# A change to a kernel

A Trainium2 kernel in raw Bass. Each change is traced through the code before it is run; then its result is given, and at the end why.

## The inputs

From the reference program:

~~~python
kernel_name = 'mk_sandwich_d2_jaxref_r8_005c8e'
~~~

The reference program's inputs, by name, type and shape:

~~~text
L0_attn_hidden_states: float32 [2, 1024, 512]
L0_attn_Wqkv: float32 [512, 544]
L0_attn_Wo: float32 [512, 512]
L0_ffn_gate_qweight: int32 [64, 1376]
L0_ffn_gate_scales: float32 [4, 1376]
L0_ffn_gate_qzeros: int32 [4, 172]
L0_ffn_gate_g_idx: int32 [512]
L0_ffn_up_qweight: int32 [64, 1376]
L0_ffn_up_scales: float32 [4, 1376]
L0_ffn_up_qzeros: int32 [4, 172]
L0_ffn_up_g_idx: int32 [512]
L0_ffn_down_qweight: int32 [172, 512]
L0_ffn_down_scales: float32 [10, 512]
L0_ffn_down_qzeros: int32 [10, 64]
L0_ffn_down_g_idx: int32 [1376]
L1_attn_mask: int32 [512, 512]
L1_attn_weight: float32 [512, 512]
L1_attn_bias: float32 [512]
L1_ffn_W_base: float32 [512, 512]
L1_ffn_b_base: float32 [512]
L1_ffn_enc0: float32 [32, 512]
L1_ffn_enc1: float32 [8, 512]
L1_ffn_coefs0: float32 [3, 512, 32]
L1_ffn_coefs1: float32 [3, 512, 8]
L1_ffn_mask0: bool [3, 512, 32]
L1_ffn_mask1: bool [3, 512, 8]
~~~

## The kernel

This version passes the check below. Parts that the changes do not touch are left out, as marked.

~~~python
from contextlib import ExitStack
import concourse.bass as bass
from concourse import mybir
ALU = mybir.AluOpType
ACT = mybir.ActivationFunctionType
AX = mybir.AxisListType
F32 = mybir.dt.float32
F32R = mybir.dt.float32r
BF16 = mybir.dt.bfloat16
I32 = mybir.dt.int32
U8 = mybir.dt.uint8
P = 128
B, S, D = 2, 1024, 512
NH, HD = 32, 16
DC = D // P
# ... lines 16 to 23 stand in the diff
PT_RING = 3
def hi(ap):
    return ap.bitcast(F32R)
def three_pass(pe, out, w_hi, w_lo, x_hi, x_lo, chunks):
    for c in range(chunks):
        pe.matmul(out, w_hi(c), x_hi(c), start=(c == 0), stop=False)
        pe.matmul(out, w_hi(c), x_lo(c), start=False, stop=False)
        last = pe.matmul(out, w_lo(c), x_hi(c), start=False, stop=(c == chunks - 1))
    return last
BLOCKS = [(0, qb) for qb in range(QB)] + [(1, qb) for qb in reversed(range(QB))]
NB = len(BLOCKS)
CHUNKS = [(b, hf) for b in range(B) for hf in range(2)]
NC = len(CHUNKS)
def chunk_of(i):
    b, qb = BLOCKS[i]
    return 2 * b + qb // 4
def keys_chunk(i):
    return chunk_of(i) if BLOCKS[i][0] == 0 else NC - 1
def segments(qb):
    w = (qb + 1) * P
    cut, at = [], 0
    while w - at > 512:
        cut.append((at, 512, False))
        at += 512
    if w - at == 384:
        cut.append((at, 256, False))
        at += 256
    return cut + [(at, w - at, True)]
def maxima_of(i):
    return [("p1", i, z, h) for z, (_, w, _) in enumerate(segments(BLOCKS[i][1])) for h in range(0, NH, 512 // w)]
QUAD0 = [0]
for _i in range(NB):
    QUAD0.append(QUAD0[-1] + 2 * (BLOCKS[_i][1] + 1))
QUADS = QUAD0[-1]
TILE_ENDS = [4 * q for q in QUAD0]
BLOCK_OF = [i for i in range(NB) for _ in range(QUAD0[i], QUAD0[i + 1])]
def quad_place(q):
    i = BLOCK_OF[q]
    return (i, *divmod(q - QUAD0[i], BLOCKS[i][1] + 1))
def diagonal(q):
    i, _, kb = quad_place(q)
    return kb == BLOCKS[i][1]
STEPPED = ("q", "kv", "wo")
FIRST = [("xt", 0, t) for t in range(4)] + [("q", 0, m) for m in range(4)] + [("kv", 0), ("vt", 0)]
def plan_order():
    took = {"p1": 216, "tile": 216, "pv": 1060, "xt": 400, "q": 700, "kv": 700, "vt": 400, "mt": 200, "ot": 400, "at": 400, "wo": 700}
    reads = {"pe": 280, "act": 270, "dve": 270, "pool": 200, "sp": 0}
    free = {"pe": 0, "act": 0, "dve": 0, "pool": 0, "sp": 0}
    end, order = {}, {e: [] for e in free}
    pend = {"act": [], "dve": [], "pool": [], "sp": []}
    p1 = [u for i in range(NB) for u in maxima_of(i)]
    at = {"p1": 0, "tile": 0, "pv": 0}
    bank_of, bank_free = [], {}
    chunk_work, finish_work, turn = [], [], []
    for u in FIRST:
        end["pe", u] = end["bank", u] = 0
        bank_of.append(u)
    opened = {0}
    end["stacked", -1] = 0
    def open_chunk(c):
        opened.add(c)
        pend["sp"].append((("load", c), 0))
    def known(*keys):
        t = 0
        for k in keys:
            if k not in end:
                return None
            t = max(t, end[k])
        return t
    def bank_ready():
        n = len(bank_of) - RING
        return known(("bank", bank_of[n])) if n >= 0 else 0
    def latest(*ts):
        return None if None in ts else max(ts)
    def pe_choices():
        out = []
        dve_load = free["dve"] + sum(690 for j, r in pend["dve"] if r <= free["pe"] + 300)
        act_load = free["act"] + sum(600 for j, r in pend["act"] if r <= free["pe"] + 300)
        if at["p1"] < len(p1):
            u = p1[at["p1"]]
# ... lines 104 to 130 left out
    def commit_pe(t, u):
# ... lines 132 to 157 left out
        elif kind == "tile":
# ... lines 159 to 161 left out
            if u[1] + 1 == TILE_ENDS[i + 1] and i + QSLOTS < NB:
                pend["sp"].append((("stack", i + QSLOTS), e))
# ... lines 164 to 286 left out
    for i in range(QSLOTS):
# ... lines 288 to 302 left out
                continue
        t, e, k, j = best
        pend[e].pop(k)
        commit(e, t, j)
    order["log"] = log
    return order
ORDER = plan_order()
def uses_in_order():
    begun, ended = list(FIRST), list(FIRST)
    for u in ORDER["pe"]:
        if u[0] in STEPPED:
            (begun if u[-1] == 0 else ended).append(u[:-1])
        elif u[0] not in ("tile", "pv"):
            begun.append(u)
            ended.append(u)
    return begun, ended
BEGUN, ENDED = uses_in_order()
AT = {u: n for n, u in enumerate(BEGUN)}
FULL = {u: n + 1 for n, u in enumerate(ENDED)}
def free_counts():
    out = {}
    for who, mine in (("act", ("wo",)), ("dve", ("p1", "xt", "q", "kv", "vt", "mt", "ot", "at"))):
        for u in FIRST + ORDER[who]:
            if u[0] in mine:
                out[u] = (who, sum(x[0] == who for x in out.values()) + 1)
    return out
FREED = free_counts()
def attention(nc, x_dram, wqkv, wo, ident_d, identb_d, mask_d, pos_d, krows_d, gmask_d, x1_dram, ident, identb, next_loads, next_in):
    with ExitStack() as ctx:
        def sb(name, shape, dt=F32):
            return ctx.enter_context(nc.sbuf_tensor(name, shape, dt))
        def sem(name):
            return ctx.enter_context(nc.semaphore(name))
        q_scratch = nc.dram_tensor("q_scratch", (NC, 2, 4, P // HD, HD, HALF), F32).ap()
        pos_scratch = nc.dram_tensor("pos_scratch", (QB, 4, NH, P), F32).ap()
        k_scratch = nc.dram_tensor("k_scratch", (ROWS2 - 4 * HD, S), F32).ap()
        mask = sb("mask", [P, 2, 512], BF16)
        gmask = sb("gmask", [P, 3])
        half_neg = sb("half_neg", [P, 4])
        wx = [sb(f"wx{i}", [P, DC, D + P]) for i in range(2)]
        wo_s = [sb(f"wo{i}", [P, DC, D]) for i in range(2)]
        xin = sb("xin", [P, 4, D])
        xT = [sb(f"xT{i}", [P, DC, HALF]) for i in range(2)]
        stats = sb("stats", [P, 4, 6])
        moments = sb("moments", [P, 4, 2])
        rstd = sb("rstd", [P, 4])
        kvf = sb("kvf", [P, HALF])
        khi = sb("khi", [4 * HD, HALF])
        KS = [sb(f"KS{b}", [P, S]) for b in range(B)]
        V = [sb(f"V{b}", [P, QB, 32]) for b in range(B)]
        QP = sb("QP", [P, 2, DC, HALF])
        QS = sb("QS", [P, QSLOTS, NH, P])
        mx = sb("mx", [P, 2, 3, NH])
        mparts = sb("mparts", [NH, 2, 2, P])
        PT = sb("PT", [P, PT_RING, 4, 512])
        wo_raw = PT[:, 0, :, :]
        raw = PT[:, 1:PT_RING, :, :].rearrange("p a b n -> p (a b n)")[:, 0:DC * (D + 2 * HD)].rearrange("p (c n) -> p c n", c=DC)
        OT = sb("OT", [P, 2, 512])
        rsum = sb("rsum", [P, 2, 16])
        A = sb("A", [P, D])
        aT = [sb(f"aT{i}", [P, DC, P]) for i in range(2)]
        ystats = sb("ystats", [P, 2, 6])
        ymom = sb("ymom", [P, 2, 2])
        yrstd = sb("yrstd", [P, 2])
        y = sb("y", [P, 2, D])
        xres = sb("xres", [P, 2, D])
        xout = sb("xout", [P, 2, D])
        bank = ctx.enter_context(nc.psum_tensor("bank", [P, RING, 512], F32))
        ST = ctx.enter_context(nc.psum_tensor("ST", [P, ST_RING, 512], F32))
        PO = ctx.enter_context(nc.psum_tensor("PO", [P, 512], F32))
        consts_in = sem("consts_in")
        stack_in = sem("stack_in")
        pos_in = sem("pos_in")
        k_in = sem("k_in")
        kpos_in = sem("kpos_in")
        w_in = sem("w_in")
        wo_in = sem("wo_in")
        wx_hi = sem("wx_hi")
        wx_lo = sem("wx_lo")
        wo_hi = sem("wo_hi")
# ... lines 383 to 388 stand in the diff
        bank_full = sem("bank_full")
        bank_free_dve = sem("bank_free_dve")
        bank_free_act = sem("bank_free_act")
        free_sem = {"act": bank_free_act, "dve": bank_free_dve}
        dve = sem("dve")
        ln_var = sem("ln_var")
        ln_rstd = sem("ln_rstd")
        xn_ready = sem("xn_ready")
        xt_hi_done = sem("xt_hi_done")
        q_hi_done = sem("q_hi_done")
        q_lo_done = sem("q_lo_done")
        q_out = sem("q_out")
        kv_copied = sem("kv_copied")
        ks_ready = sem("ks_ready")
        v_ready = sem("v_ready")
        qs_in = [sem(f"qs_in{i}") for i in range(QSLOTS)]
        mx_ready = sem("mx_ready")
        m_hi_done = sem("m_hi_done")
        m_lo_done = sem("m_lo_done")
        m_in = [sem(f"m_in{i}") for i in range(QSLOTS)]
        st_full = sem("st_full")
        p_done = sem("p_done")
        pv_done = sem("pv_done")
        ot_done = sem("ot_done")
        at_hi_done = sem("at_hi_done")
        y_var = sem("y_var")
        y_rstd = sem("y_rstd")
        y_ready = sem("y_ready")
        x1_ready = sem("x1_ready")
        x1_out = [sem(f"x1_out{i}") for i in range(2)]
        def at(u):
            return bank[:, AT[u] % RING, :]
        def full(eng, u):
            eng.wait_ge(bank_full, FULL[u])
        def freed(eng, u):
            who, count = FREED[u]
            eng.wait_ge(free_sem[who], count)
        def row0(i):
            return BLOCKS[i][0] * S + BLOCKS[i][1] * P
        block = ctx.enter_context(nc.Block())
        @block.sync
        def _(sp):
            def load_x(c):
                if c:
                    freed(sp, ("xt", c - 1, 3))
                sp.dma_start(xin[:, :, :], x_dram[c * HALF:(c + 1) * HALF, :].rearrange("(t p) d -> p t d", p=P)).then_inc(x_in, 16)
            load_x(0)
            for dst, src in ((ident, ident_d), (gmask, gmask_d)):
                sp.dma_start(dst[:], src).then_inc(consts_in, 16)
            sp.dma_start(raw[:, :, :], wqkv.rearrange("(c p) n -> p c n", p=P)).then_inc(w_in, 16)
            for dst, src in ((identb, identb_d), (mask, mask_d)):
                sp.dma_start(dst[:], src).then_inc(stack_in, 16)
            sp.dma_start(k_scratch, krows_d).then_inc(k_in, 16)
            sp.dma_start(pos_scratch, pos_d).then_inc(pos_in, 16)
            sp.dma_start(wo_raw, wo.rearrange("(c p) n -> p c n", p=P)).then_inc(wo_in, 16)
            sp.wait_ge(k_in, 16)
            for b in range(B):
                sp.dma_start(KS[b][4 * HD:ROWS2, :], k_scratch).then_inc(kpos_in, 16)
            sp.wait_ge(pos_in, 16)
            def q_parts_out(c, m):
                for part, ready in enumerate((q_hi_done, q_lo_done)):
                    sp.wait_ge(ready, 4 * c + m + 1)
                    sp.dma_start(q_scratch[c, part, m].rearrange("h d q -> (h d) q"), QP[:, part, m, :]).then_inc(q_out, 16)
            def stack(i):
                qb, slot, c = BLOCKS[i][1], i % QSLOTS, chunk_of(i)
                cols = slice(qb % 4 * P, qb % 4 * P + P)
# ... lines 455 to 464 stand in the diff
                    sp.wait_ge(ready, i + 1)
                    sp.dma_start(QS[ROWS1 + part:ROWS1 + part + 1, slot, :, :], mparts[:, i % 2, part, :]).then_inc(m_in[slot], 16)
            def load_res(i):
                if i >= 2:
                    sp.wait_ge(x1_ready, i - 1)
                sp.dma_start(xres[:, i % 2, :], x_dram[row0(i):row0(i) + P, :]).then_inc(res_in[i % 2], 16)
            def store_x1(i):
                sp.wait_ge(x1_ready, i + 1)
                sp.dma_start(x1_dram[row0(i):row0(i) + P, :], xout[:, i % 2, :]).then_inc(x1_out[i % 2], 16)
            for m in range(4):
                q_parts_out(0, m)
            load_res(0)
            load_res(1)
            for kind, i, *m in ORDER["sp"]:
                if kind == "stack":
                    stack(i)
                elif kind == "mdma":
                    stack_max(i)
                elif kind == "qout":
                    q_parts_out(i, *m)
                elif kind == "load":
                    load_x(i)
                elif kind == "store":
                    store_x1(i)
                    if i + 2 < NB:
                        load_res(i + 2)
            for dst, src in next_loads:
                sp.dma_start(dst, src, allow_slow_non_contiguous=True).then_inc(next_in, 16)
            for i in range(2):
                sp.wait_ge(x1_out[i], 16 * NB // 2)
            sp.wait_ge(next_in, 16 * len(next_loads))
# ... lines 496 to 501 stand in the diff
                pool.tensor_tensor(rstd[:, :], moments[:, :, 1], half_neg[:, :], ALU.pow).then_inc(ln_rstd, 1)
            def normalize(c):
                chunk_rstd(c)
                pool.wait_ge(ln_rstd, c + 1)
                for t in range(4):
                    pool.tensor_scalar(xin[:, t, :], xin[:, t, :], moments[:, t, 0:1], rstd[:, t:t + 1], ALU.subtract, ALU.mult).then_inc(xn_ready, 1)
            def finish(i):
                k = i % 2
                pool.wait_ge(y_var, i + 1)
                pool.tensor_tensor(yrstd[:, k:k + 1], ymom[:, k, 1:2], half_neg[:, 0:1], ALU.pow).then_inc(y_rstd, 1)
                pool.wait_ge(y_rstd, i + 1)
                pool.tensor_scalar(y[:, k, :], y[:, k, :], ymom[:, k, 0:1], yrstd[:, k:k + 1], ALU.subtract, ALU.mult).then_inc(y_ready, 1)
                pool.wait_ge(y_ready, i + 1)
                pool.wait_ge(res_in[k], 16 * (i // 2 + 1))
                if i >= 2:
                    pool.wait_ge(x1_out[k], 16 * (i // 2))
                pool.tensor_tensor(xout[:, k, :], y[:, k, :], xres[:, k, :], ALU.add).then_inc(x1_ready, 1)
            chunk_rstd(0)
            pool.wait_ge(wo_hi, 1)
            pool.tensor_tensor(hi(wo_s[1][:, :, :]), wo_raw, wo_s[0][:, :, :], ALU.subtract).then_inc(wo_lo, 1)
            for kind, i in ORDER["pool"]:
                if kind == "norm":
                    normalize(i)
                elif kind == "fin":
                    finish(i)
        @block.scalar
        def _(act):
            act.wait_ge(w_in, 16)
            act.activation(hi(wx[0][:, :, 0:D]), raw[:, :, 0:D], ACT.Copy).then_inc(wx_hi, 1)
            for g in range(8):
                src = raw[:, :, D + HD:D + 2 * HD] if g >= 4 else raw[:, :, D:D + HD]
                act.activation(hi(wx[0][:, :, D + g * HD:D + (g + 1) * HD]), src, ACT.Copy).then_inc(wx_hi, 1)
            def copy_out(u):
                kind = u[0]
                full(act, u)
                if kind == "xt":
                    _, c, t = u
                    act.activation(hi(xT[0][:, :, t * P:(t + 1) * P]), at(u).rearrange("p (c q) -> p c q", c=DC), ACT.Copy).then_inc(xt_hi_done, 1)
                elif kind == "q":
                    _, c, m = u
                    if c:
                        act.wait_ge(q_out, 128 * c)
                    act.activation(hi(QP[:, 0, m, :]), at(u), ACT.Copy, scale=HD ** -0.5).then_inc(q_hi_done, 1)
                elif kind == "kv":
                    act.activation(hi(khi[:, :]), at(u)[0:4 * HD, :], ACT.Copy).then_inc(kv_copied, 1)
                    act.activation(kvf[:, :], at(u), ACT.Copy).then_inc(kv_copied, 1)
                elif kind == "mt":
                    i = u[1]
                    if i >= 2:
                        act.wait_ge(m_in[(i - 2) % QSLOTS], 32 * ((i - 2) // QSLOTS + 1))
                    act.activation(hi(mparts[:, i % 2, 0, :]), at(u)[0:NH, 0:P], ACT.Copy).then_inc(m_hi_done, 1)
                elif kind == "at":
                    act.activation(hi(aT[0][:, :, :]), at(u).rearrange("p (c q) -> p c q", c=DC), ACT.Copy).then_inc(at_hi_done, 1)
                elif kind == "wo":
                    i = u[1]
                    if i >= 2:
                        act.wait_ge(x1_ready, i - 1)
                    act.activation(y[:, i % 2, :], at(u), ACT.Copy).then_inc(bank_free_act, 1)
            def exponential(n):
                quad = n // 4
                act.wait_ge(st_full, n + 1)
                if n % 4 == 0 and quad >= PT_RING:
                    act.wait_ge(pv_done, quad - PT_RING + 1)
                act.activation(PT[:, quad % PT_RING, n % 4, :], ST[:, n % ST_RING, :], ACT.Exp).then_inc(p_done, 1)
            def sums_out(i, a):
                act.wait_ge(pv_done, QUAD0[i] + (a + 1) * (BLOCKS[i][1] + 1))
                if i:
                    full(act, ("ot", i - 1, a))
                act.activation(OT[:, a, :], PO[:, :], ACT.Copy).then_inc(ot_done, 1)
            for u in FIRST[:-1]:
                copy_out(u)
            act.wait_ge(wo_in, 16)
            act.activation(hi(wo_s[0][:, :, :]), wo_raw, ACT.Copy).then_inc(wo_hi, 1)
            act.wait_ge(wo_lo, 1)
            for u in ORDER["act"]:
                if u[0] == "exp":
                    exponential(u[1])
                elif u[0] == "evac":
                    sums_out(*u[1:])
                else:
                    copy_out(u)
        @block.vector
        def _(v):
# ... lines 585 to 592 left out
            for b in range(B):
                v.memset(V[b][:, :, 0:HD], 0.0).then_inc(v_set, 1)
                v.memset(V[b][:, :, HD:HD + 1], 1.0).then_inc(v_set, 1)
                v.memset(V[b][:, :, HD + 1:32], 0.0).then_inc(v_set, 1)
# ... lines 597 to 621 left out
            def take(u):
                kind = u[0]
                if kind == "xt":
                    _, c, t = u
                    v.wait_ge(xt_hi_done, 4 * c + t + 1)
                    cols = slice(t * P, (t + 1) * P)
                    v.tensor_tensor(hi(xT[1][:, :, cols]), at(u).rearrange("p (c q) -> p c q", c=DC), xT[0][:, :, cols], ALU.subtract).then_inc(bank_free_dve, 1)
                elif kind == "q":
                    _, c, m = u
                    v.wait_ge(q_hi_done, 4 * c + m + 1)
                    v.scalar_tensor_tensor(hi(QP[:, 1, m, :]), at(u), HD ** -0.5, QP[:, 0, m, :], ALU.mult, ALU.subtract).then_inc(q_lo_done, 1)
                    v.wait_ge(q_lo_done, 4 * c + m + 1)
                    v.sem_inc(bank_free_dve, 1)
                elif kind == "kv":
# ... lines 636 to 638 left out
                    v.scalar_tensor_tensor(hi(KS[b][0:4 * HD, hf * HALF:(hf + 1) * HALF]), khi[:, :], gmask[0:4 * HD, 0:1], at(u)[0:4 * HD, :],
# ... lines 640 to 642 left out
                elif kind == "vt":
# ... lines 644 to 648 left out
                    v.tensor_copy(V[b][:, 4 * hf:4 * hf + 4, 0:HD], at(u).rearrange("p (t r) -> p t r", t=4)[:, :, 4 * HD:5 * HD]).then_inc(v_ready, 1)
# ... lines 650 to 657 left out
                elif kind == "ot":
                    _, i, a = u
                    full(v, u)
                    link(v.reciprocal(rsum[:, a, :], at(u).rearrange("p (s c) -> p s c", c=32)[:, :, HD]))
                    v.tensor_tensor(A[:, a * 256:(a + 1) * 256].rearrange("p (j i d) -> p i j d", j=4, i=4),
                                    at(u).rearrange("p (i j c) -> p i j c", j=4, c=32)[:, :, :, 0:HD],
                                    rsum[:, a, :].rearrange("p (i j) -> p i j", j=4).unsqueeze(3).to_broadcast([P, 4, 4, HD]),
# ... lines 665 to 679 left out
            for g in range(9):
                src = raw[:, :, 0:D] if g == 0 else raw[:, :, D + HD:D + 2 * HD] if g > 4 else raw[:, :, D:D + HD]
                cols = slice(0, D) if g == 0 else slice(D + (g - 1) * HD, D + g * HD)
# ... lines 683 to 699 left out
        def _(pe):
# ... lines 701 to 704 left out
            def row_max(u):
                _, i, z, h = u
                (b, qb), slot = BLOCKS[i], i % QSLOTS
                k0, w, diag = segments(qb)[z]
                m = 512 // w
                if u == maxima_of(i)[0]:
                    pe.wait_ge(qs_in[slot], 80 * (i // QSLOTS + 1))
                    pe.wait_ge(ks_ready, keys_chunk(i) + 1)
                bank_for(u)
                for j in range(m):
                    last = pe.matmul(at(u)[:, j * w:(j + 1) * w], hi(QS[0:ROWS1, slot, h + j, :]), hi(KS[b][0:ROWS1, k0:k0 + w]),
# ... lines 716 to 720 left out
            def fill(u, step=None):
# ... lines 722 to 730 left out
                elif kind in ("q", "kv"):
# ... lines 732 to 735 left out
                    cols = slice(u[2] * P, (u[2] + 1) * P) if kind == "q" else slice(D, D + P)
# ... lines 737 to 771 left out
            def scores(n):
                i, a, kb = quad_place(n // 4)
                b, slot, h = BLOCKS[i][0], i % QSLOTS, 16 * a + 4 * (n % 4)
                if n == TILE_ENDS[i]:
                    pe.wait_ge(m_in[slot], 32 * (i // QSLOTS + 1))
# ... lines 777 to 779 left out
                last = pe.matmul(dst, hi(KS[b][0:ROWS2, kb * P:(kb + 1) * P]), hi(QS[0:ROWS2, slot, h:h + 4, :]), start=True, stop=not diag)
# ... lines 781 to 783 left out
            def values(q):
                i, a, kb = quad_place(q)
                b, qb = BLOCKS[i]
# ... lines 787 to 791 left out
                for j in range(4):
                    last = pe.matmul(PO[32 * j:32 * (j + 1), :], V[b][:, kb, :], PT[:, q % PT_RING, j, :], start=(kb == 0), stop=(kb == qb))
# ... lines 794 to 810 left out
NT = -(-INTER // P)
# ... lines 812 to 829 left out
def dequantize(nc, mats, ident, identb, shifts, group_ids, gidx, spare, gu, wd, next_loads, next_in):
    with ExitStack() as ctx:
        def sb(name, shape, dt=F32):
            return ctx.enter_context(nc.sbuf_tensor(name, shape, dt))
        def sem(name):
            return ctx.enter_context(nc.semaphore(name))
# ... lines 836 to 915 left out
        def _(v):
# ... lines 917 to 924 left out
            for m in range(3):
                at = slice(DQ_COL[m], DQ_COL[m] + (NT if m == 2 else DC))
# ... lines 927 to 1010 left out
def ffn(nc, x1_dram, xin, x_in, ident, gu, wd, x2_dram, next_loads, next_in):
    with ExitStack() as ctx:
        def sb(name, shape, dt=F32):
            return ctx.enter_context(nc.sbuf_tensor(name, shape, dt))
        def sem(name):
            return ctx.enter_context(nc.semaphore(name))
# ... lines 1017 to 1030 left out
        init = sem("f_init")
# ... lines 1032 to 1078 left out
        def _(pool):
# ... lines 1080 to 1086 left out
            with pool.Fori(0, FB // 2) as it:
                for r in range(2):
                    blk = it * 2 + r
                    for n in range(NT):
                        if n == 2:
                            block_rstd(blk + 1)
                        w, slot = tile_w(n), (r * NT + n) % 2
                        pool.wait_ge(h_hi, blk * NT + n + 1)
                        pool.tensor_tensor(hi(h_parts[1][0:w, slot, :]), h[0:w, slot, :], h_parts[0][0:w, slot, :],
# ... lines 1096 to 1099 left out
        def _(act):
# ... lines 1101 to 1105 left out
            with act.Fori(0, FB // 2) as it:
                for r in range(2):
                    blk = it * 2 + r
                    for kind, n in ffn_events():
# ... lines 1110 to 1116 left out
                        w, slot = tile_w(n), (r * NT + n) % 2
                        act.wait_ge(h_lo, blk * NT + n + 1)
                        act.activation(h[0:w, slot, :], src[0:w, 0, :], ACT.Silu).then_inc(sil_done, 1)
                        act.wait_ge(h_ready, blk * NT + n + 2)
                        act.wait_ge(down_done, blk * NT + n + 1)
                        act.activation(hi(h_parts[0][0:w, slot, :]), h[0:w, slot, :], ACT.Copy).then_inc(h_hi, 1)
        @block.vector
        def _(v):
# ... lines 1125 to 1143 left out
            def xt_lo(ring, t, src, n):
                v.wait_ge(xthi, n + 1)
                at = slice(t * P, (t + 1) * P)
# ... lines 1147 to 1153 left out
            with v.Fori(0, FB // 2) as it:
                for r in range(2):
                    blk = it * 2 + r
                    base = blk * 16 + 8
                    for kind, n in ffn_events():
# ... lines 1159 to 1165 left out
                        w, slot = tile_w(n), (r * NT + n) % 2
                        v.wait_ge(sil_done, blk * NT + n + 1)
                        v.tensor_tensor(h[0:w, slot, :], h[0:w, slot, :], src[0:w, 1, :], ALU.mult).then_inc(h_ready, 1)
# ... lines 1169 to 1197 left out
        def _(pe):
# ... lines 1199 to 1207 left out
            with pe.Fori(0, FB // 2) as it:
                for r in range(2):
                    blk = it * 2 + r
                    for kind, n in ffn_events():
                        w, slot = tile_w(n), (r * NT + n) % 2
                        if kind == "down":
# ... lines 1214 to 1216 left out
                            for t in range(4):
                                at = slice(t * P, (t + 1) * P)
                                pe.matmul(Y[:, t, :], hi(h_parts[0][0:w, slot, at]), hi(wd[0][0:w, n, :]), start=(n == 0), stop=False)
                                pe.matmul(Y[:, t, :], hi(h_parts[0][0:w, slot, at]), hi(wd[1][0:w, n, :]), start=False, stop=False)
                                last = pe.matmul(Y[:, t, :], hi(h_parts[1][0:w, slot, at]), hi(wd[0][0:w, n, :]), start=False, stop=(n == NT - 1))
# ... lines 1222 to 1231 left out
                        at = slice(n * P, n * P + w)
# ... lines 1233 to 1248 left out
        def sem(name):
            return ctx.enter_context(nc.semaphore(name))
# ... lines 1251 to 1270 left out
        on = sb("l_on", [P, DC * D // BLK])
# ... lines 1272 to 1307 left out
        init = sem("l_init")
# ... lines 1309 to 1518 left out
                    last = pe.transpose(psum[:, 4 + c, n * P:(n + 1) * P], wm[:, n, c * P:(c + 1) * P], ident[:, :])
                last.then_inc(a_turned, 1)
            transposes(0, 0)
            pe.wait_ge(csum_ready, 1)
            for c in range(DC):
                last = pe.matmul(psum[0:R, MID, :], csum[:, 1, c, :], fourier[:, c, :], start=(c == 0), stop=(c == DC - 1))
            last.then_inc(M_done, 1)
            pe.wait_ge(wT_lo, DC)
            pe.wait_ge(wb_in, 16)
            for c in range(DC):
                if c >= 2:
                    pe.wait_ge(wbT_ready, c - 1)
                for n in range(DC):
                    last = pe.transpose(psum[:, BASE + c % 2, n * P:(n + 1) * P], wb[:, n, c * P:(c + 1) * P], ident[:, :])
                last.then_inc(b_turned, 1)
                if c == 0:
                    pe.wait_ge(M_ready, 1)
                if c >= 2:
                    pe.wait_ge(wsum_ready, c - 1)
                pe.matmul(psum[:, DELTA + c % 2, :], E[:, c * P:(c + 1) * P], M[:, :], start=True, stop=True).then_inc(delta_done, 1)
            pe.wait_ge(wsum_ready, DC)
            pe.wait_ge(ones_set, 1)
            pe.wait_ge(b_ready, 2)
            with pe.Fori(0, GROUPS) as g:
                for k in range(L_STEPS):
                    transposes(g, k + 1)
                    l = k // DUOS
                    if k == DUOS:
                        pe.wait_ge(wT_lo, 2 * DC)
                    pe.wait_ge(yn_ready, g * (2 * L_STEPS) + 2 * k + 2)
                    for t in range(2):
                        pe.wait_ge(xtlo, g * (2 * L_STEPS) + 2 * k + t + 5)
                        for c in range(DC):
                            pe.matmul(prod[:, k % 2, t, :], hi(xT[0][:, k % 2, t, c, :]), hi(wT[l][0][:, c, :]), start=(c == 0), stop=False)
                            pe.matmul(prod[:, k % 2, t, :], hi(xT[0][:, k % 2, t, c, :]), hi(wT[l][1][:, c, :]), start=False, stop=False)
                            pe.matmul(prod[:, k % 2, t, :], hi(xT[1][:, k % 2, t, c, :]), hi(wT[l][0][:, c, :]), start=False, stop=False)
                        pe.matmul(prod[:, k % 2, t, :], hi(ones[:, :]), hi(bias[l][:, :]), start=False, stop=True).then_inc(y_done, 1)
def program(nc, ins, outs):
    x = ins["L0_attn_hidden_states"].rearrange("b s d -> (b s) d")
    out = outs[0].rearrange("b s d -> (b s) d")
    x1 = nc.dram_tensor("x1_dram", (B * S, D), F32).ap()
    x2 = nc.dram_tensor("x2_dram", (B * S, D), F32).ap()
    mats = [tuple(ins[f"L0_ffn_{m}_{k}"] for k in ("qweight", "scales", "qzeros", "g_idx")) for m in ("gate", "up", "down")]
    with ExitStack() as whole, nc.allow_low_precision(reason="float32r parts of exact splits"):
        def sb(name, shape, dt=F32):
            return whole.enter_context(nc.sbuf_tensor(name, shape, dt))
        ident = sb("ident", [P, P])
        identb = sb("identb", [P, P], BF16)
        shifts = sb("shifts", [P, 1], I32)
        group_ids = sb("group_ids", [P, 2 * G_ROWS + 1])
        gidx = sb("gidx", [P, DQ_COLS], I32)
        dq_in = whole.enter_context(nc.semaphore("dq_in"))
        dq_loads = group_index_loads(mats, gidx) + [(group_ids[:, :], ins["c_groups"]), (shifts[:, :], ins["c_shift"])]
        attention(nc, x, ins["L0_attn_Wqkv"], ins["L0_attn_Wo"], ins["c_ident"], ins["c_identb"], ins["c_mask"], ins["c_pos"],
                  ins["c_krows"], ins["c_gmask"], x1, ident, identb, dq_loads, dq_in)
        wa = sb("l1_wa", [P, DC, D])
        mi = sb("l1_mask", [P, DC, D], I32)
        ahead_in = whole.enter_context(nc.semaphore("l1_ahead_in"))
        with ExitStack() as ctx:
            gu = [ctx.enter_context(nc.sbuf_tensor(f"gu{i}", [P, 2, DC, INTER], F32)) for i in range(2)]
            wd = [ctx.enter_context(nc.sbuf_tensor(f"wd{i}", [P, NT, D], F32)) for i in range(2)]
            xin = ctx.enter_context(nc.sbuf_tensor("f_xin", [P, 4, D], F32))
            x_in = ctx.enter_context(nc.semaphore("f_x_in"))
            dequantize(nc, mats, ident, identb, shifts, group_ids, gidx, (mi, wa), gu, wd,
                       [(xin[:, :, :], x1[0:HALF, :].rearrange("(t p) d -> p t d", p=P))], x_in)
            ffn(nc, x1, xin, x_in, ident, gu, wd, x2,
                ((mi, ins["L1_attn_mask"]), (wa, ins["L1_attn_weight"])), ahead_in)
        layer1(nc, x2, wa, mi, ahead_in, ins["L1_attn_bias"], ins["L1_ffn_W_base"], ins["L1_ffn_b_base"],
               (ins["L1_ffn_enc0"], ins["L1_ffn_enc1"]), (ins["L1_ffn_coefs0"], ins["L1_ffn_coefs1"]),
               (ins["L1_ffn_mask0"], ins["L1_ffn_mask1"]), ident, ins["c_blockones"], ins["c_gmask"], ins["c_fourier"], out)
def shape_constants(np):
    bf = np.dtype("bfloat16")
    def parts(a):
        bits = a.astype(np.float32).view(np.uint32)
        first = ((bits + np.uint32(0x7FF) + ((bits >> np.uint32(12)) & np.uint32(1))) & np.uint32(0xFFFFF000)).view(np.float32)
        return first, a.astype(np.float32) - first
    slope = ((2.0 ** (-0.25)) ** np.arange(1, NH + 1, dtype=np.float64)).astype(np.float32)
    pos = np.zeros((QB, 4, NH, P), np.float32)
    for qb in range(QB):
        for k, part in enumerate(parts(slope) + parts((slope * np.float32(-qb * P)).astype(np.float32))):
# ... lines 1599 to 1605 stand in the diff
    q, k = np.arange(P)[:, None], np.arange(P)[None]
    mask = np.where(k > q, np.float32(-1e30), np.float32(0))
    t = np.arange(D, dtype=np.float64)[None, :]
    o = np.arange(D)[:, None]
    angle = 2.0 * np.pi * ((o + 1) // 2) * t / D
    fourier = np.sqrt(2.0 / D) * np.where(o % 2 == 1, np.cos(angle), np.sin(angle))
    fourier[0] = 1.0 / np.sqrt(D)
    fourier[D - 1] = np.cos(np.pi * t[0]) / np.sqrt(D)
    groups = np.zeros((P, 2 * G_ROWS + 1), np.float32)
    groups[:, 0:2 * G_ROWS] = np.arange(2 * G_ROWS) % G_ROWS
    groups[G_ROWS:2 * G_ROWS, 2 * G_ROWS] = -1.0
    return {
        "c_shift": (BITS * (np.arange(P, dtype=np.int32) % PACK))[:, None],
        "c_groups": groups,
        "c_blockones": np.kron(np.eye(P // BLK), np.ones((BLK, BLK))).astype(np.float32),
        "c_fourier": fourier.astype(np.float32),
        "c_ident": np.eye(P, dtype=np.float32),
        "c_identb": np.eye(P, dtype=np.float32).astype(bf),
        "c_mask": np.stack([np.tile(mask, (1, 4)), np.tile(mask.T, (1, 4))], 1).astype(bf),
        "c_pos": pos,
        "c_krows": krows,
        "c_gmask": gm,
    }
_INS = (['L0_attn_hidden_states', 'L0_attn_Wqkv', 'L0_attn_Wo']
        + [f'L0_ffn_{m}_{k}' for m in ('gate', 'up', 'down') for k in ('qweight', 'scales', 'qzeros', 'g_idx')]
        + ['L1_attn_mask', 'L1_attn_weight', 'L1_attn_bias', 'L1_ffn_W_base', 'L1_ffn_b_base', 'L1_ffn_enc0', 'L1_ffn_enc1',
           'L1_ffn_coefs0', 'L1_ffn_coefs1', 'L1_ffn_mask0', 'L1_ffn_mask1'])
_OUTS = [((B, S, D), 'float32')]
def kernel(**inputs):
    import numpy as _np
    import concourse.bacc as _bacc
    from concourse import mybir as _mybir
    from concourse.bass_utils import run_bass_kernel_spmd as _run
    nc = _bacc.Bacc("TRN2", target_bir_lowering=False, num_devices=1)
    arrays, ins, outs = {}, {}, []
    given = {name: _np.ascontiguousarray(inputs[name]) for name in _INS}
    given.update(shape_constants(_np))
    for name, a in given.items():
        arrays[f"in_{name}_dram"] = a
        ins[name] = nc.dram_tensor(f"in_{name}_dram", a.shape, _mybir.dt.from_np(a.dtype), kind="ExternalInput").ap()
    for i, (shape, dtype) in enumerate(_OUTS):
        dt = _mybir.dt.from_np(_np.dtype(dtype))
        outs.append(nc.dram_tensor(f"out_{i}_dram", shape, dt, kind="ExternalOutput").ap())
    program(nc, ins, outs)
    r = _run(nc, [arrays], core_ids=[0])
    got = tuple(r.results[0][f"out_{i}_dram"] for i in range(len(_OUTS)))
    return got[0]
~~~

## The check

Each version is built for the chip and then run in the instruction-level simulator with its race detector on. The run must end, and the outputs must be finite and agree with the reference within bounds. A version can fail by a data race, a semaphore race, a deadlock, NaN or inf, wrong values, a read of memory that it has not written, or a refusal by the build. The simulator fills memory that was never written with NaN and refuses most reads of bytes that still belong to an earlier tile.

## Change 1, to the kernel above

~~~diff
--- before.py
+++ after.py
@@ -16,8 +16,9 @@
 QB = S // P
 HALF = 512
 EPS = 1e-5
-ROWS1 = 4 * HD + 4
-ROWS2 = ROWS1 + 2
+ROWS1 = P - 2
+ROWS2 = P
+POS = slice(4 * HD, 4 * HD + 4)
 QSLOTS = 4
 RING = 4
 ST_RING = 3
@@ -383,6 +384,7 @@
         wo_lo = sem("wo_lo")
         init = sem("init")
         v_set = sem("v_set")
+        qs_zero = sem("qs_zero")
         waited = sem("waited")
         x_in = sem("x_in")
         res_in = [sem(f"res_in{i}") for i in range(2)]
@@ -455,10 +457,12 @@
                 sp.wait_ge(q_out, 128 * (c + 1))
                 if i >= QSLOTS:
                     sp.wait_ge(st_full, TILE_ENDS[i - QSLOTS + 1])
+                else:
+                    sp.wait_ge(qs_zero, i + 1)
                 for k, part in enumerate((0, 0, 1, 1)):
                     sp.dma_start(QS[k * HD:(k + 1) * HD, slot, :, :],
                                  q_scratch[c, part, :, :, :, cols].rearrange("m h d q -> d (m h) q")).then_inc(qs_in[slot], 16)
-                sp.dma_start(QS[4 * HD:ROWS1, slot, :, :], pos_scratch[qb]).then_inc(qs_in[slot], 16)
+                sp.dma_start(QS[POS, slot, :, :], pos_scratch[qb]).then_inc(qs_in[slot], 16)
             def stack_max(i):
                 slot = i % QSLOTS
                 for part, ready in enumerate((m_hi_done, m_lo_done)):
@@ -496,6 +500,8 @@
         @block.gpsimd
         def _(pool):
             pool.memset(half_neg[:, :], -0.5).then_inc(init, 1)
+            for slot in range(QSLOTS):
+                pool.memset(QS[:, slot, :, :], 0.0).then_inc(qs_zero, 1)
             pool.wait_ge(init, 1)
             def chunk_rstd(c):
                 pool.wait_ge(ln_var, c + 1)
@@ -1599,7 +1605,8 @@
             pos[qb, k] = part[:, None]
     krows = np.ones((ROWS2 - 4 * HD, S), np.float32)
     krows[0:2] = np.arange(S)
-    krows[4:6] = -1.0
+    krows[4:-2] = 0.0
+    krows[-2:] = -1.0
     gm = np.zeros((P, 3), np.float32)
     gm[1, 2] = -1.0
     gm[HD:2 * HD, 0] = gm[3 * HD:4 * HD, 0] = -1.0
~~~

### Trace

1. Hunks in order.
 - Constants: `ROWS1` goes from 4*16+4 = 68 to 126 and `ROWS2` from 70 to 128. `POS` = partitions 64 to 67.
 - A new semaphore, `qs_zero`.
 - `stack(i)`: for i < 4 a new wait `qs_zero >= i + 1`. The position DMA now targets `QS[POS, ...]`.
 - Pool: four memsets of `QS[:, slot, :, :]`, each followed by `qs_zero` +1, placed between the `half_neg` memset and `pool.wait_ge(init, 1)`.
 - `krows`: `krows[4:-2]` = 0 and `krows[-2:]` = -1.
 - Through the constants, with no edited line: the shapes of `k_scratch` and `krows`, the KS load, `stack_max` and the matmuls in `row_max` and `scores`.

2. The row layout, with numbers. `k_scratch` is `(ROWS2 - 4 * HD, S)` = (64, 1024). `krows` has 64 rows: 0 and 1 hold arange, 2 and 3 hold one, 4 to 61 hold zero, 62 and 63 hold -1. The KS load writes `KS[b][4 * HD:ROWS2, :]`, partitions 64 to 127, from those 64 rows, so the shapes agree. KS rows 64-65 are key position, 66-67 are one, 68-125 are zero, 126-127 are -1.

3. The matching QS rows. Four DMAs fill k*16 to k*16+15, so partitions 0 to 63. `QS[POS, ...]` takes four partitions from `pos_scratch[qb]`, shape (4, 32, 128), against `QS[64:68, slot, :, :]`, also (4, 32, 128). Slope parts meet key position, and the offset parts meet one. `stack_max` writes `QS[ROWS1 + part:ROWS1 + part + 1, ...]`, now partitions 126 and 127, where KS holds -1. Subtraction of the two maximum parts is therefore kept. Would a slice from 68 in the old layout still be used anywhere printed? Both `row_max` and `scores` use the constants, so no old number survives there.

4. Do the products of the padding alter sums? In `row_max` rows 68 to 125 contribute QS zero times KS zero. In `scores` the same 58 rows do. Zero terms leave the fp32 sum unchanged provided both sides are finite, so both need a writer before the first read.

5. KS side. Partitions 70 to 127 had no printed writer before; the enlarged DMA now writes all of 64 to 127 for both b. SP waits `k_in >= 16` after the `k_scratch` store, before those loads, and the full 16 means the DRAM data has landed. The PE's wait on `kpos_in` is in lines left out. The number of these DMAs and their increments is unchanged at two times 16, so a threshold that covered the smaller loads covers the larger ones. The vector writes to `KS[b][0:4 * HD, ...]` stay below partition 64.

6. QS side, first trips. For i = 0, Pool's memset of slot 0 covers all 128 partitions and signals on completion. SP runs `sp.wait_ge(qs_zero, 1)` before the five DMAs into slot 0. They add 80 to `qs_in[0]`; `row_max` waits `qs_in[slot] >= 80 * (0 // 4 + 1)` = 80. The chain is memset, `qs_zero`, SP, DMA, `qs_in`, PE, so the zero rows are ordered before the PE even though no DMA writes them. For i = 3 the threshold is 4, which needs all four memsets.

7. Can `qs_zero >= 1` be met by the memset of another slot? All increments come from one queue. Each Q7 core takes instruction N+1 only after its share of N, and by the Trainium skill's GPSIMD page an instruction completes once all eight cores are done. Memset 1 therefore cannot complete before memset 0, and i + 1 names exactly the first i + 1 slots. Consecutive memsets write different slots, so the lack of a barrier between cores touches no shared byte. `qs_zero` is never cleared or incremented elsewhere in the printed lines.

8. Rows 126 and 127 have two writers: memset and `stack_max`. SP must have passed the slot's `qs_zero` wait before it issues `stack_max(i)`, if `stack(i)` precedes it in SP's list. The max DMA needs `m_hi_done >= i + 1`, which comes from the maxima of block i, and those need `qs_in` at 80. So the order is forced by data, whatever the planner chose.

9. Middle and last trips. For i = 4, slot 0 again, SP takes the `st_full >= TILE_ENDS[1]` branch, which means every score matmul of block 0 has finished reading. The DMAs rewrite 0 to 67; 68 to 125 keep the zeros, since no printed instruction writes them after the memset. For i = 15, slot 3, `qs_in[3]` must reach 80 * 4 = 320: five DMAs over four uses, so it is reached. `m_in[3]` must reach 32 * 4 = 128: two DMAs over four uses. `row_max` stops at partition 125, so it neither reads nor races the max rows being loaded.

10. Deadlock? The four memsets have no wait before them on Pool, so SP's new wait is always met. They delay `chunk_rstd(0)`, which only postpones work. `pool.wait_ge(init, 1)` still follows the `half_neg` memset.

11. Space and operand legality. QS was already `[P, QSLOTS, NH, P]` and KS `[P, S]`, so SBUF does not grow. Contraction over 126 or 128 partitions fits the 128-row array, and the moving width stays at most 512. A Pool memset into SBUF is legal. The DMA destinations take partitions through dim 0.

12. Is the data type of the memset a refusal? `pool.memset(QS[:, slot, :, :], 0.0)` writes the buffer as F32, while PE reads it through `hi(...)`, F32R. Compute producers of such operands are printed with `hi` outputs, for example `hi(KS[b][0:4 * HD, ...])`; the QS DMAs themselves write plain F32 views. Zero is exact in either type, so values cannot suffer. The Trainium skill does not say whether a producer must carry the F32R type, so this remains a build risk without a printed line that shows a refusal.

13. Weighing. No value, order or initialisation fault follows from the printed lines. The riskiest new access is PE's read of QS rows 68 to 125, which only the memset writes; `sp.wait_ge(qs_zero, i + 1)` followed by the `qs_in` wait closes it. The remaining doubt is the F32 memset feeding F32R matmuls. The forecast is a pass.

Verdict before the run: it passes the check (chance of passing: 72 in 100).

### Result

The version passed the check.

## Why change 1 passed

A near version failed with a data race:

~~~text
RaceCondition: Serialization hazard (Pool instruction with Q7 core 4 writing SBUF partitions 64-79 then Pool instruction with Q7 core 0 writing SBUF partitions 64-79): the earlier instruction is Pool instruction #5 and engine Pool is only synchronized with Pool instructions through #4 when the current instruction issues; two Q7 cores both reading, or both writing, the same 16 SBUF partitions at the same time can corrupt data and hang the Pool engine (seen on trn2 hardware). Make the Pool engine wait for the earlier instruction's completion before it issues the current one.
Earlier instruction:
[cut]
~~~

From that version to this one:

~~~diff
--- before.py
+++ after.py
@@ -502,5 +502,5 @@
             pool.memset(half_neg[:, :], -0.5).then_inc(init, 1)
             for slot in range(QSLOTS):
-                pool.memset(QS[4 * HD:P, slot, :, :], 0.0).then_inc(qs_zero, 1)
+                pool.memset(QS[:, slot, :, :], 0.0).then_inc(qs_zero, 1)
             pool.wait_ge(init, 1)
             def chunk_rstd(c):
~~~

It most easily breaks on which Q7 core writes which partitions. Pool issues the `half_neg` memset and the four `QS` memsets with no wait between them, and `pool.wait_ge(init, 1)` comes only after them. The Trainium skill's GPSIMD page states that consecutive Pool instructions are no barrier between cores: one core may start the next instruction while another still writes.

The near version zeroed `QS[4 * HD:P, slot, :, :]`, which starts at partition 64. Cores are counted from the operand's start, so core 0 takes 64-79. An operand starting at 0 gives those partitions to core 4. The message reports that pair, with Pool instruction #5 as the earlier one. That is likely the `half_neg[:, :]` memset against the first `QS` memset, as the message does not name the lines. The buffers differ, yet the rule in the message concerns two cores both writing the same 16 partitions.

`pool.memset(QS[:, slot, :, :], 0.0)` starts at 0, as `half_neg[:, :]` does, so core 4 serves 64-79 in both and no second core meets it.

The zeros also land before their readers: SP waits `qs_zero >= i + 1` before loading the slot, and PE waits for `qs_in` at 80 before its first use. The simulator pass itself was not run on a chip.

The trace in hindsight. The forecast was right. Steps 6 and 9 carry the initialisation and reuse argument, and their counts hold: 80 at first use, and 320 and 128 at block 15; step 4's count of 58 padding rows holds too. Step 7 raised the missing barrier between cores but closed it with "touches no shared byte". Those words are true, yet the rule concerns 16-partition groups written by different cores, in whatever buffers. The line that closes it is the start at partition 0, which the trace never weighed, and `half_neg` was not set beside the first `QS` memset there. Step 5 leaned on the left-out `kpos_in` wait. The pass settles, for build and simulator, step 12's doubt about F32 memsets feeding F32R reads.

To carry over. When a change adds Pool instructions back to back with no wait, compare the operands' start partitions: different starts can put two Q7 cores on the same 16 partitions even in different buffers.
